# First layer norm's statistics and reciprocal deviation run two row tiles ahead of the attention output, with the VectorE and GpSimd semaphore counts renumbered

A Trainium2 kernel in raw Bass, reviewed for correctness before it was run.

## The reference

~~~python
import numpy as np
import jax
import jax.numpy as jnp
def _softmax(x, axis=-1):
    return jax.nn.softmax(x, axis=axis)
def _gelu(x):
    return jax.nn.gelu(x, approximate=True)
def _silu(x):
    return jax.nn.silu(x)
def _sigmoid(x):
    return jax.nn.sigmoid(x)
def _layernorm(x, axis=-1, eps=1e-05):
    m = jnp.mean(x, axis=axis, keepdims=True)
    v = jnp.var(x, axis=axis, keepdims=True)
    return (x - m) / jnp.sqrt(v + eps)
def _scatter_add(tgt, idx, src, axis=0):
    return tgt.at[idx].add(src)
def _segment_sum(src, seg, n):
    return jax.ops.segment_sum(src, seg, n)
kernel_name = 'mk_flamingo_gated_d1_seqx_r4_825e32'
def setup_inputs(seed: int=0):
    np.random.seed(seed)
    _w = jnp.asarray
    def _rec_inputs():
        import jax
        import jax.numpy as jnp
        _rk = jax.random.key(seed)
        x = 7.22e-05 + 1 * jax.random.normal(jax.random.fold_in(_rk, 1), (4, 512, 512), jnp.float32)
        _lenS = 512 - jax.random.randint(jax.random.fold_in(_rk, 7), (4,), 0, max(1, 512 // 4) + 1, jnp.int32)
        _lenS2 = 512 - jax.random.randint(jax.random.fold_in(_rk, 8), (4,), 0, max(1, 512 // 4) + 1, jnp.int32)
        _ctx_1024P = jax.random.normal(jax.random.fold_in(_rk, 11), (4, 16, 256), jnp.float32)
        _ctx_1024c = jax.random.dirichlet(jax.random.fold_in(_rk, 511), 0.3 * jnp.ones((16,), jnp.float32), (4, 512))
        _ctx_1024t = jnp.einsum('bsk,bkd->bsd', _ctx_1024c, _ctx_1024P)
        _ctx_1024t = _ctx_1024t * jax.lax.rsqrt(jnp.mean(jnp.square(_ctx_1024t)) + 1e-12) * 0.953939
        ctx_1024 = 2.81802e-05 + 1.00001 * (_ctx_1024t + 0.3 * jax.random.normal(jax.random.fold_in(_rk, 611), (4, 512, 256), jnp.float32))
        _g = jax.random.normal(jax.random.fold_in(_rk, 9001), (2, 1), jnp.float32)
        _g = jnp.sign(_g) * jnp.maximum(jnp.abs(_g), 1.0) + (_g == 0) * 1.0
        g_xattn = _g[0]
        g_ffn = _g[1]
        return (x, ctx_1024, g_xattn, g_ffn)
    x, ctx_1024, g_xattn, g_ffn = _rec_inputs()
    def _L0_xattn_setup():
        import jax, jax.numpy as jnp
        import numpy as np
        key = jax.random.key(seed)
        ks = jax.random.split(key, 6)
        B, L, N, C, D = (8, 128, 512, 256, 128)
        return {'teacher_logits': jax.random.normal(ks[0], (B, L, N), dtype=jnp.float32), 'teacher_features': jax.random.normal(ks[1], (B, N, C), dtype=jnp.float32), 'Wq': jax.random.normal(ks[2], (D, C), dtype=jnp.float32) * (1.0 / np.sqrt(C)), 'bq': jnp.zeros((D,), dtype=jnp.float32), 'Wk': jax.random.normal(ks[3], (D, C), dtype=jnp.float32) * (1.0 / np.sqrt(C)), 'bk': jnp.zeros((D,), dtype=jnp.float32)}
    _L0_xattn_all = _L0_xattn_setup()
    _L0_xattn_in = {k: v for k, v in _L0_xattn_all.items() if k in ('Wq', 'bq', 'Wk', 'bk')}
    del _L0_xattn_all
    def _L0_ffn_setup():
        import jax, jax.numpy as jnp
        import numpy as np
        D_MODEL = 512
        D_EXPERT = 2048
        EPS = 1e-08
        def ternary_quant(w):
            scale = jnp.mean(jnp.abs(w)) + EPS
            q = jnp.clip(jnp.round(w / scale), -1.0, 1.0) * scale
            return w + jax.lax.stop_gradient(q - w)
        key = jax.random.key(seed)
        k_x, k_up, k_gate, k_down = jax.random.split(key, 4)
        std_in = 1.0 / np.sqrt(D_MODEL)
        std_exp = 1.0 / np.sqrt(D_EXPERT)
        return {'x': jax.random.normal(k_x, (4, 512, D_MODEL), dtype=jnp.float32), 'W_up': jax.random.normal(k_up, (D_EXPERT, D_MODEL), dtype=jnp.float32) * std_in, 'W_gate': jax.random.normal(k_gate, (D_EXPERT, D_MODEL), dtype=jnp.float32) * std_in, 'W_down': jax.random.normal(k_down, (D_MODEL, D_EXPERT), dtype=jnp.float32) * std_exp}
    _L0_ffn_all = _L0_ffn_setup()
    _L0_ffn_in = {k: v for k, v in _L0_ffn_all.items() if k in ('W_up', 'W_gate', 'W_down')}
    del _L0_ffn_all
    return {'x': x, 'ctx_1024': ctx_1024, 'g_xattn': g_xattn, 'g_ffn': g_ffn, 'L0_xattn_Wq': _L0_xattn_in['Wq'], 'L0_xattn_bq': _L0_xattn_in['bq'], 'L0_xattn_Wk': _L0_xattn_in['Wk'], 'L0_xattn_bk': _L0_xattn_in['bk'], 'L0_ffn_W_up': _L0_ffn_in['W_up'], 'L0_ffn_W_gate': _L0_ffn_in['W_gate'], 'L0_ffn_W_down': _L0_ffn_in['W_down']}
def reference(x, ctx_1024, g_xattn, g_ffn, L0_xattn_Wq, L0_xattn_bq, L0_xattn_Wk, L0_xattn_bk, L0_ffn_W_up, L0_ffn_W_gate, L0_ffn_W_down):
    import jax
    import jax.numpy as jnp
    def _L0_xattn_ref(teacher_logits, teacher_features, Wq, bq, Wk, bk):
        import jax, jax.numpy as jnp
        import numpy as np
        query = jnp.einsum('bnc,dc->bnd', teacher_features, Wq) + bq
        key = jnp.einsum('bnc,dc->bnd', teacher_features, Wk) + bk
        energy = jnp.einsum('bnd,bmd->bnm', query, key)
        attention = jax.nn.softmax(energy, axis=-1)
        x_m = jnp.einsum('bln,bmn->blm', teacher_logits, attention)
        return x_m
    def _L0_ffn_ref(x, W_up, W_gate, W_down):
        import jax, jax.numpy as jnp
        import numpy as np
        D_MODEL = 512
        D_EXPERT = 2048
        EPS = 1e-08
        def ternary_quant(w):
            scale = jnp.mean(jnp.abs(w)) + EPS
            q = jnp.clip(jnp.round(w / scale), -1.0, 1.0) * scale
            return w + jax.lax.stop_gradient(q - w)
        wu = ternary_quant(W_up)
        wg = ternary_quant(W_gate)
        wd = ternary_quant(W_down)
        up = jnp.einsum('bsd,ed->bse', x, wu)
        gate = jnp.einsum('bsd,ed->bse', x, wg)
        hidden = jax.nn.silu(up) * gate
        return jnp.einsum('bse,de->bsd', hidden, wd)
    x = x + jnp.tanh(g_xattn[0]) * _L0_xattn_ref(_layernorm(x, axis=-1), ctx_1024, L0_xattn_Wq, L0_xattn_bq, L0_xattn_Wk, L0_xattn_bk)
    x = x + jnp.tanh(g_ffn[0]) * _L0_ffn_ref(_layernorm(x, axis=-1), L0_ffn_W_up, L0_ffn_W_gate, L0_ffn_W_down)
    return x
_drawn_inputs = setup_inputs
def setup_inputs(seed=0):
    import zlib
    import numpy as np
    out = dict(_drawn_inputs(seed))
    spreads = {'L0_xattn_bq': (0.0, 0.1), 'L0_xattn_bk': (0.0, 0.1)}
    factors = {}
    for name, (base, spread) in spreads.items():
        noise = np.random.default_rng([zlib.crc32(name.encode()), seed]).standard_normal(out[name].shape)
        drawn = base * np.exp(spread * noise) if base else spread * noise
        out[name] = jnp.asarray(drawn.astype(out[name].dtype))
    for name, factor in factors.items():
        out[name] = (out[name] * factor).astype(out[name].dtype)
    return out
~~~

## The kernel before

This version passed the check below.

~~~python
from contextlib import ExitStack
import concourse.bass as bass
from concourse import mybir
def gated_block_kernel(nc, x, xT, ctxT, wqkT, bqk, gates, wugT, wdT, out):
    F32, F16, BF16 = mybir.dt.float32, mybir.dt.float16, mybir.dt.bfloat16
    ALU, ACT, AX = mybir.AluOpType, mybir.ActivationFunctionType, mybir.AxisListType
    ds = bass.ds
    P = 128
    NB, ROWS, DM = x.shape
    NC = ctxT.shape[2]
    KD = DM // P
    NT = ROWS // P
    NE = wdT.shape[1]
    WCOLS = NE * KD * P
    NABS = 4
    ACOLS = WCOLS // NABS
    TCH = WCOLS // (2 * NT)
    LN_EPS, Q_EPS = 1e-5, 1e-8
    XS = 2.0 ** 10
    HS = 2.0 ** -3
    assert (NB, NT, KD, NE) == (4, 4, 4, 16) and DM * XS * XS < 65504.0 ** 2 and DM * DM * HS < 65504.0
    stack = ExitStack()
    with stack:
        def sb(name, shape, dt=F32):
            return stack.enter_context(nc.sbuf_tensor(name, shape, dt))
        def sem(name):
            return stack.enter_context(nc.semaphore(name))
        x_sb = sb("x_sb", [P, NB * NT * DM])
        xt_sb = sb("xt_sb", [P, NT, KD, P])
        xh = sb("xh", [P, NB * KD * ROWS], F16)
        xl = sb("xl", [P, NB * KD * ROWS], F16)
        w_st = sb("w_st", [P, 2 * WCOLS])
        t_ug = sb("t_ug", [P, 2 * WCOLS], BF16)
        NCTX, NQK, NAT = NC * ROWS, ROWS, KD * ROWS
        shared = sb("shared", [P, NCTX + 2 * NQK + 2 * NAT + 2 * DM])
        o = 0
        ctx_sb = shared[:, o:o + NCTX]; o += NCTX
        q_sb = shared[:, o:o + NQK]; o += NQK
        k_sb = shared[:, o:o + NQK]; o += NQK
        AT0 = o; o += 2 * NAT
        p_sb = [shared[:, o + j * DM:o + (j + 1) * DM] for j in range(2)]
        t_d = shared[:, 0:WCOLS // 2].bitcast(BF16)
        o = AT0 + NAT
        a_sb = [shared[:, o + j * ROWS:o + (j + 1) * ROWS] for j in range(2)]; o += 2 * ROWS
        h_sb = [shared[:, o + j * ROWS:o + (j + 1) * ROWS] for j in range(2)]; o += 2 * ROWS
        hh = [shared[:, o + j * ROWS // 2:o + (j + 1) * ROWS // 2].bitcast(F16) for j in range(2)]; o += ROWS
        hl = [shared[:, o + j * ROWS // 2:o + (j + 1) * ROWS // 2].bitcast(F16) for j in range(2)]; o += ROWS
        x2n = [sb(f"x2n{j}", [P, DM]) for j in range(2)]
        below = sb("below", [P, TCH], BF16)
        wqk = sb("wqk", [P, NC, 2, P])
        bqk_sb = sb("bqk_sb", [P, 2])
        gate_sb = sb("gate_sb", [P, 2])
        tanh_sb = sb("tanh_sb", [P, 2])
        ident = sb("ident", [P, P])
        mhalf = sb("mhalf", [P, 1])
        mone = sb("mone", [P, 1])
        nmax = sb("nmax", [P, NT])
        zsum = sb("zsum", [P, NT])
        rz = sb("rz", [P, NT])
        st1, mv1 = sb("st1", [P, NT, 6]), sb("mv1", [P, NT, 2])
        st2, mv2 = sb("st2", [P, NT, 6]), sb("mv2", [P, NT, 2])
        ve1, r1, tr1, km1 = (sb(n, [P, NT]) for n in ("ve1", "r1", "tr1", "km1"))
        ve2, r2 = sb("ve2", [P, NT]), sb("r2", [P, NT])
        wabs_all = sb("wabs", [P, 3 * 2 * NT])
        wabs = wabs_all[:, :].rearrange("p (m c) -> p m c", m=3)
        wabs_gate = wabs[:, 1, :]
        wred = sb("wred", [P, 3, 8])
        scale = sb("scale", [P, 3])
        thr = sb("thr", [P, 3])
        nthr = sb("nthr", [P, 3])
        su = sb("su", [P, 1])
        kap0, kap = sb("kap0", [P, 1]), sb("kap", [P, 1])
        c0, c1, c_out = sb("c0", [P, 1]), sb("c1", [P, 1]), sb("c_out", [P, 1])
        bank = [stack.enter_context(nc.psum_tensor(f"bank{j}", [P, 512], F32)) for j in range(8)]
        ps_q, ps_k = bank[0], bank[1]
        ps_e = bank[2:4]
        ps_x = bank[4:6]
        ps_pt, ps_x2t = bank[6], bank[7]
        ps_up, ps_gate = [bank[0], bank[2]], [bank[1], bank[3]]
        ps_o = bank[4:8]
        d_qk, d_gate, d_ctx, d_x, d_out = (sem(n) for n in ("d_qk", "d_gate", "d_ctx", "d_x", "d_out"))
        d_xt = [sem(f"d_xt{i}") for i in range(NT)]
        d_w = [[sem(f"d_w{m}{c}") for c in range(NABS)] for m in range(3)]
        s_id, s_const, s_tanh, s_abs, s_red, s_thr, s_coef = (
            sem(n) for n in ("s_id", "s_const", "s_tanh", "s_abs", "s_red", "s_thr", "s_coef"))
        s_proj, s_e, s_pt, s_xm, s_x2t = (sem(n) for n in ("s_proj", "s_e", "s_pt", "s_xm", "s_x2t"))
        s_qk, s_exp, s_at, s_y, s_xh = (sem(n) for n in ("s_qk", "s_exp", "s_at", "s_y", "s_xh"))
        s_max, s_rz, s_pn, s_bs, s_ln1, s_x1, s_ln2, s_x2n, s_xl = (
            sem(n) for n in ("s_max", "s_rz", "s_pn", "s_bs", "s_ln1", "s_x1", "s_ln2", "s_x2n", "s_xl"))
        s_below, s_below_d, s_tug, s_td = (sem(n) for n in ("s_below", "s_below_d", "s_tug", "s_td"))
        s_pool, s_r1, s_r2 = sem("s_pool"), sem("s_r1"), sem("s_r2")
        s_up, s_gt, s_dn, s_bank = (sem(n) for n in ("s_up", "s_gt", "s_dn", "s_bank"))
        s_a, s_hh, s_h, s_hl, s_out = (sem(n) for n in ("s_a", "s_hh", "s_h", "s_hl", "s_out"))
        def x_tile(b, i):
            return x_sb[:, ds(b * (NT * DM) + i * DM, DM)]
        def at_batch(b):
            return shared[:, ds((b % 2) * NAT + AT0, NAT)].rearrange("p (k m) -> p k m", k=KD)
        def ln_batch(t, b):
            return t[:, ds(b * (KD * ROWS), KD * ROWS)].rearrange("p (k t) -> p k t", k=KD)
        def hold(eng, s, value):
            eng.wait_ge(s, value)
            eng.nop(nofuse=True)
        block = stack.enter_context(nc.Block())
        @block.sync
        def _(sp):
            sp.dma_start(wqk[:, :, :, :], wqkT).then_inc(d_qk, 16)
            sp.dma_start(bqk_sb[:, :], bqk).then_inc(d_qk, 16)
            def load_ctx(b):
                sp.dma_start(ctx_sb, ctxT[ds(b, 1)].rearrange("b p c r -> p (b c r)")).then_inc(d_ctx, 16)
            def load_xt(b, i):
                sp.dma_start(xt_sb[:, i, :, :],
                             xT[ds(b, 1), i].rearrange("b p k t -> p (b k) t")).then_inc(d_xt[i], 16)
            load_ctx(0)
            sp.dma_start(gate_sb[:, :], gates).then_inc(d_gate, 16)
            for i in range(NT):
                load_xt(0, i)
            for c in range(NABS):
                if c == 1:
                    sp.wait_ge(s_proj, 2)
                    load_ctx(1)
                sp.dma_start(w_st[:, c * ACOLS:(c + 1) * ACOLS],
                             wugT[0][:, c * ACOLS:(c + 1) * ACOLS]).then_inc(d_w[0][c], 16)
            for c in range(NABS):
                sp.dma_start(w_st[:, WCOLS + c * ACOLS:WCOLS + (c + 1) * ACOLS],
                             wugT[1][:, c * ACOLS:(c + 1) * ACOLS]).then_inc(d_w[1][c], 16)
            with sp.Fori(0, NB - 2) as b:
                sp.wait_ge(s_proj, b * 2 + 4)
                load_ctx(b + 2)
                for i in range(NT):
                    sp.wait_ge(s_xm, b * NT + i + 1)
                    load_xt(b + 1, i)
            def load_down(c):
                sp.wait_ge(s_tug, 2 * c + 2)
                sp.dma_start(w_st[:, c * ACOLS:(c + 1) * ACOLS],
                             wdT.rearrange("p e n -> p (e n)")[:, c * ACOLS:(c + 1) * ACOLS]).then_inc(d_w[2][c], 16)
            load_down(0)
            load_down(1)
            for i in range(NT):
                sp.wait_ge(s_xm, (NB - 2) * NT + i + 1)
                load_xt(NB - 1, i)
                if i == 2:
                    load_down(2)
            load_down(3)
            with sp.Fori(0, NB) as b:
                for j in range(NT):
                    sp.wait_ge(s_out, b * NT + j + 1)
                    sp.dma_start(out[ds(b, 1), j * P:(j + 1) * P, :].rearrange("b p n -> p (b n)"),
                                 x_tile(b, j)).then_inc(d_out, 16)
            sp.wait_ge(d_out, 16 * NB * NT)
        @block.gpsimd
        def _(pool):
            def load_x(b):
                if b > 0:
                    pool.wait_ge(d_x, 16 * b)
                pool.dma_start(x_sb[:, b * NT * DM:(b + 1) * NT * DM].rearrange("p (i n) -> p i n", i=NT),
                               x[b].rearrange("(i p) n -> p i n", p=P)).then_inc(d_x, 16)
            pool.memset(ident[:, :], 0.0).then_inc(s_id, 1)
            pool.memset(mhalf[:, :], -0.5).then_inc(s_const, 1)
            pool.memset(mone[:, :], -1.0).then_inc(s_const, 1)
            pool.wait_ge(s_id, 1)
            pool.affine_select(out=ident[:, :], in_=ident[:, :], compare_op=ALU.not_equal, fill=1.0, base=0,
                               pattern=[[-1, P]], channel_multiplier=1).then_inc(s_id, 1)
            pool.wait_ge(d_qk, 32)
            load_x(0)
            reds = [0]
            def red(ins):
                reds[0] += 1
                ins.then_inc(s_red, 1)
                pool.wait_ge(s_red, reds[0])
            def weight_scale(m):
                pool.wait_ge(s_abs, (NABS, NABS + 2 * NT, 2 * NABS + 2 * NT)[m])
                if m == 1:
                    red(pool.tensor_tensor(wred[:, m, 0:4], wabs[:, m, 0:4], wabs[:, m, 4:8], ALU.add))
                four = wred[:, m, 0:4] if m == 1 else wabs[:, m, 0:4]
                red(pool.tensor_tensor(wred[:, m, 4:6], four[:, 0:2], four[:, 2:4], ALU.add))
                red(pool.tensor_tensor(wred[:, m, 6:7], wred[:, m, 4:5], wred[:, m, 5:6], ALU.add))
                red(pool.partition_all_reduce(wred[:, m, 7:8], wred[:, m, 6:7], P, bass.bass_isa.ReduceOp.add))
                red(pool.tensor_scalar(scale[:, m:m + 1], wred[:, m, 7:8], 1.0 / (P * WCOLS), Q_EPS, ALU.mult, ALU.add))
                red(pool.tensor_scalar(thr[:, m:m + 1], scale[:, m:m + 1], 0.5, 0.0, ALU.mult, ALU.add))
                pool.tensor_scalar(nthr[:, m:m + 1], scale[:, m:m + 1], -0.5, 0.0, ALU.mult, ALU.add).then_inc(s_thr, 1)
            CH = 5
            def rstd1(b, i):
                n = (b * NT + i) * CH
                hold(pool, s_ln1, b * NT + i + 1)
                pool.tensor_scalar(ve1[:, i:i + 1], mv1[:, i, 1:2], LN_EPS, 1.0, ALU.add, ALU.mult).then_inc(s_pool, 1)
                hold(pool, s_pool, n + 1)
                pool.tensor_tensor(r1[:, i:i + 1], ve1[:, i:i + 1], mhalf[:, :], ALU.pow).then_inc(s_pool, 1)
                hold(pool, s_pool, n + 2)
                pool.tensor_tensor(tr1[:, i:i + 1], r1[:, i:i + 1], tanh_sb[:, 0:1], ALU.mult).then_inc(s_pool, 1)
                hold(pool, s_pool, n + 3)
                pool.tensor_scalar(km1[:, i:i + 1], mv1[:, i, 0:1], tr1[:, i:i + 1], -1.0, ALU.mult, ALU.mult)\
                    .then_inc(s_r1, 1)
            def rstd2(b, i):
                n = (b * NT + i) * CH + 3
                hold(pool, s_ln2, b * NT + i + 1)
                pool.tensor_scalar(ve2[:, i:i + 1], mv2[:, i, 1:2], LN_EPS, XS ** -2, ALU.add, ALU.mult)\
                    .then_inc(s_pool, 1)
                hold(pool, s_pool, n + 1)
                pool.tensor_tensor(r2[:, i:i + 1], ve2[:, i:i + 1], mhalf[:, :], ALU.pow).then_inc(s_pool, 1)
                hold(pool, s_pool, n + 2)
                pool.nop().then_inc(s_r2, 1)
            pool.wait_ge(s_tanh, 1)
            pool.wait_ge(s_const, 2)
            rstd1(0, 0)
            load_x(1)
            def attention(b, first=False, last=False):
                for i in range(NT):
                    rstd2(b, i)
                    if i + 1 < NT:
                        rstd1(b, i + 1)
                    elif not last:
                        rstd1(b + 1, 0)
                    if first and i == 1:
                        load_x(2)
                    if last and i == 0:
                        weight_scale(1)
                if first:
                    load_x(3)
                    weight_scale(0)
                    red(pool.tensor_scalar(kap0[:, :], scale[:, 0:1], XS / HS, 0.0, ALU.mult, ALU.add))
                    red(pool.tensor_tensor(kap[:, :], kap0[:, :], mone[:, :], ALU.pow))
                    pool.tensor_scalar(su[:, :], scale[:, 0:1], 1.0 / XS, 0.0, ALU.mult, ALU.add).then_inc(s_coef, 1)
                if last:
                    weight_scale(2)
            attention(0, first=True)
            with pool.Fori(1, NB - 1) as b:
                attention(b)
            attention(NB - 1, last=True)
            red(pool.tensor_tensor(c0[:, :], scale[:, 0:1], scale[:, 1:2], ALU.mult))
            red(pool.tensor_scalar(c1[:, :], scale[:, 2:3], c0[:, :], 1.0 / HS, ALU.mult, ALU.mult))
            pool.tensor_tensor(c_out[:, :], c1[:, :], tanh_sb[:, 1:2], ALU.mult).then_inc(s_coef, 1)
        @block.tensor
        def _(pe):
            def project(b, m):
                if m == 0:
                    pe.wait_ge(d_ctx, (b + 1) * 16)
                for c in range(NC):
                    last = pe.matmul((ps_q, ps_k)[m][:, :], wqk[:, c, m, :], ctx_sb[:, c * ROWS:(c + 1) * ROWS],
                                     start=(c == 0), stop=(c == NC - 1))
                last.then_inc(s_proj, 1)
            def energy(b, i):
                if i == 0:
                    pe.wait_ge(s_qk, b * 2 + 2)
                if i >= 2:
                    pe.wait_ge(s_exp, b * NT + i - 1)
                pe.matmul(ps_e[i % 2][:, :], q_sb[:, i * P:(i + 1) * P], k_sb, start=True, stop=True).then_inc(s_e, 1)
            def transpose_p(b, i):
                pe.wait_ge(s_pn, b * NT + i + 1)
                pe.wait_ge(s_at, b * NT + i)
                for k in range(KD):
                    last = pe.transpose(ps_pt[:, k * P:(k + 1) * P], p_sb[i % 2][:, k * P:(k + 1) * P], ident[:, :])
                last.then_inc(s_pt, 1)
            def mix(b, i):
                if i == 0:
                    pe.wait_ge(s_at, b * NT + NT)
                pe.wait_ge(d_xt[i], (b + 1) * 16)
                if not (isinstance(b, int) and b * NT + i < 2):
                    pe.wait_ge(s_x1, b * NT + i - 1)
                at = at_batch(b)
                for k in range(KD):
                    last = pe.matmul(ps_x[i % 2][:, :], xt_sb[:, i, k, :], at[:, k, :],
                                     start=(k == 0), stop=(k == KD - 1))
                last.then_inc(s_xm, 1)
            def transpose_x(g, i):
                pe.wait_ge(s_x2n, g + 1)
                pe.wait_ge(s_xl, g)
                for k in range(KD):
                    last = pe.transpose(ps_x2t[:, k * P:(k + 1) * P], x2n[i % 2][:, k * P:(k + 1) * P], ident[:, :])
                last.then_inc(s_x2t, 1)
            pe.wait_ge(d_qk, 32)
            pe.wait_ge(s_id, 2)
            project(0, 0)
            project(0, 1)
            energy(0, 0)
            energy(0, 1)
            for i in range(NT - 1):
                if i == NT - 2:
                    project(1, 0)
                transpose_p(0, i)
                if i + 2 < NT:
                    energy(0, i + 2)
            def attention(b, first=False, last=False):
                if not (first or last):
                    project(b + 1, 0)
                if not (first or last):
                    transpose_x(b * NT - 2, NT - 2)
                transpose_p(b, NT - 1)
                if not last:
                    project(b + 1, 1)
                for i in range(NT):
                    mix(b, i)
                    if last:
                        transpose_x(b * NT + i - 2, (i - 2) % NT)
                    if not last:
                        if i == 0:
                            energy(b + 1, 0)
                            energy(b + 1, 1)
                        else:
                            transpose_p(b + 1, i - 1)
                        if i in (1, 2):
                            energy(b + 1, i + 1)
                    if not last and not (first and i == 0) and i < NT - 1:
                        transpose_x(b * NT + i - 1, i - 1)
            attention(0, first=True)
            with pe.Fori(1, NB - 1) as b:
                attention(b)
            attention(NB - 1, last=True)
            def up_gate(b, e, par, free=True, head=False, between=None):
                if free:
                    pe.wait_ge(s_h, b * NE + e - 1)
                hi, lo = ln_batch(xh, b), ln_batch(xl, b)
                for m, (ps, done) in enumerate(((ps_up, s_up), (ps_gate, s_gt))):
                    if head and m == 1:
                        pe.wait_ge(s_tug, e + (WCOLS // TCH + 1))
                    for k in range(KD):
                        w = t_ug[:, ds(e * (KD * P) + (m * WCOLS + k * P), P)]
                        pe.matmul(ps[par][:, :], w, hi[:, k, :], start=(k == 0), stop=False)
                        last = pe.matmul(ps[par][:, :], w, lo[:, k, :], start=False, stop=(k == KD - 1))
                    last.then_inc(done, 1)
                    if m == 0 and between:
                        between()
            def down(b, e, par, first=False, last=False, head=False):
                if head:
                    pe.wait_ge(s_td, e + 1)
                pe.wait_ge(s_hl, b * NE + e + 1)
                w = t_d[:, ds(e * DM, DM)]
                for j in range(NT):
                    if first and not head:
                        pe.wait_ge(s_out, b * NT + j - (NT - 1))
                    pe.matmul(ps_o[j][:, :], hh[par][:, j * P:(j + 1) * P], w, start=first, stop=False)
                    ins = pe.matmul(ps_o[j][:, :], hl[par][:, j * P:(j + 1) * P], w, start=False, stop=last)
                    if last:
                        ins.then_inc(s_bank, 1)
                    elif j == NT - 1:
                        ins.then_inc(s_dn, 1)
            def ffn(b, head=False, tail=False):
                up_gate(b, 1, 1, free=not head, head=head)
                down(b, 0, 0, first=True, head=head)
                with pe.Fori(1, NE // 2) as r:
                    up_gate(b, r * 2, 0, head=head)
                    down(b, r * 2 - 1, 1, head=head)
                    up_gate(b, r * 2 + 1, 1, head=head)
                    down(b, r * 2, 0, head=head)
                if not tail:
                    up_gate(b + 1, 0, 0)
                down(b, NE - 1, 1, last=True, head=head)
            up_gate(0, 0, 0, free=False, head=True, between=lambda: transpose_x(NB * NT - 2, NT - 2))
            transpose_x(NB * NT - 1, NT - 1)
            ffn(0, head=True)
            with pe.Fori(1, NB - 1) as b:
                ffn(b)
            ffn(NB - 1, tail=True)
        @block.scalar
        def _(act):
            def sum_abs(m, c):
                act.wait_ge(d_w[m][c], 16)
                cols = slice(c * ACOLS, (c + 1) * ACOLS)
                junk = (t_d if m == 2 else t_ug)[:, cols]
                act.activation(junk, w_st[:, cols], ACT.Abs, accum_out=wabs[:, m, c:c + 1]).then_inc(s_abs, 1)
            def sum_abs_gate(chunk):
                cols = ds(chunk * TCH + WCOLS, TCH)
                act.activation(t_ug[:, cols], w_st[:, cols], ACT.Abs,
                               accum_out=wabs_gate[:, ds(chunk, 1)]).then_inc(s_abs, 1)
            def bias_qk(b, m):
                if m == 0 and not (isinstance(b, int) and b == 0):
                    act.wait_ge(s_e, b * NT)
                act.wait_ge(s_proj, b * 2 + m + 1)
                act.activation((q_sb, k_sb)[m], (ps_q, ps_k)[m][:, :], ACT.Identity,
                               bias=bqk_sb[:, m:m + 1]).then_inc(s_qk, 1)
            def exp_row(b, i):
                if not (isinstance(b, int) and b * NT + i < 2):
                    act.wait_ge(s_pt, b * NT + i - 1)
                act.wait_ge(s_max, b * NT + i + 1)
                act.activation(p_sb[i % 2], ps_e[i % 2][:, :], ACT.Exp, bias=nmax[:, i:i + 1],
                               accum_out=zsum[:, i:i + 1]).then_inc(s_exp, 1)
            def norm_p(b, i):
                act.wait_ge(s_rz, b * NT + i + 1)
                act.activation(p_sb[i % 2], p_sb[i % 2], ACT.Copy, scale=rz[:, i:i + 1]).then_inc(s_pn, 1)
            def copy_at(b, i):
                act.wait_ge(s_pt, b * NT + i + 1)
                act.activation(at_batch(b)[:, :, i * P:(i + 1) * P],
                               ps_pt[:, :].rearrange("p (k m) -> p k m", k=KD), ACT.Copy).then_inc(s_at, 1)
            def scale_mix(b, i):
                act.wait_ge(s_xm, b * NT + i + 1)
                act.wait_ge(s_r1, b * NT + i + 1)
                act.activation(ps_x[i % 2][:, :], ps_x[i % 2][:, :], ACT.Identity, bias=km1[:, i:i + 1],
                               scale=tr1[:, i:i + 1]).then_inc(s_y, 1)
            def high_x(b, i, g):
                act.wait_ge(s_x2t, g + 1)
                act.activation(ln_batch(xh, b)[:, :, i * P:(i + 1) * P],
                               ps_x2t[:, :].rearrange("p (k t) -> p k t", k=KD), ACT.Copy).then_inc(s_xh, 1)
            act.wait_ge(d_gate, 16)
            act.activation(tanh_sb[:, :], gate_sb[:, :], ACT.Tanh).then_inc(s_tanh, 1)
            act.wait_ge(d_qk, 32)
            bias_qk(0, 0)
            bias_qk(0, 1)
            exp_row(0, 0)
            exp_row(0, 1)
            norm_p(0, 0)
            norm_p(0, 1)
            for i in range(NT - 1):
                copy_at(0, i)
                if i + 2 < NT:
                    exp_row(0, i + 2)
                    norm_p(0, i + 2)
            def attention(b, first=False, last=False):
                if not last:
                    bias_qk(b + 1, 0)
                if not (first or last):
                    high_x(b - 1, NT - 2, b * NT - 2)
                copy_at(b, NT - 1)
                if not last:
                    bias_qk(b + 1, 1)
                for i in range(NT):
                    scale_mix(b, i)
                    if last:
                        high_x(b if i > 1 else b - 1, (i - 2) % NT, b * NT + i - 2)
                    if not last:
                        if i == 0:
                            exp_row(b + 1, 0)
                            exp_row(b + 1, 1)
                        else:
                            copy_at(b + 1, i - 1)
                        if i in (1, 2):
                            exp_row(b + 1, i + 1)
                        if 0 < i < NT - 1:
                            high_x(b, i - 1, b * NT + i - 1)
                    if i == 0 and not (first or last):
                        high_x(b - 1, NT - 1, b * NT - 1)
                    if not last and i == 0:
                        norm_p(b + 1, 0)
                        norm_p(b + 1, 1)
                    if not last and i == 1:
                        norm_p(b + 1, 2)
                    if not last and i == NT - 1:
                        norm_p(b + 1, NT - 1)
                    if first:
                        sum_abs(0, i)
                    elif not last:
                        sum_abs_gate(b * NT + (i - NT))
                    else:
                        sum_abs(2, i)
            attention(0, first=True)
            for c in range(NABS):
                act.wait_ge(d_w[1][c], 16)
            with act.Fori(1, NB - 1) as b:
                attention(b)
            attention(NB - 1, last=True)
            high_x(NB - 1, NT - 2, NB * NT - 2)
            high_x(NB - 1, NT - 1, NB * NT - 1)
            def silu(b, e, par, head=False):
                act.wait_ge(s_up, b * NE + e + 1)
                if not head:
                    act.wait_ge(s_h, b * NE + e - 1)
                act.activation(a_sb[par], ps_up[par][:, :], ACT.Silu, scale=su[:, :]).then_inc(s_a, 1)
            def high_h(b, e, par, head=False):
                act.wait_ge(s_h, b * NE + e + 1)
                if isinstance(e, int) and e == 1 and not head:
                    act.wait_ge(s_bank, b * NT)
                elif isinstance(e, int) and e == 0 and not head:
                    act.wait_ge(s_dn, b * (NE - 1))
                elif not isinstance(e, int):
                    act.wait_ge(s_dn, b * (NE - 1) + e - 1)
                act.activation(hh[par], h_sb[par], ACT.Copy).then_inc(s_hh, 1)
            def ffn(b, head=False):
                for e in range(2):
                    silu(b, e, e, head)
                    high_h(b, e, e, head)
                with act.Fori(1, NE // 2) as r:
                    for e in range(2):
                        silu(b, r * 2 + e, e)
                        high_h(b, r * 2 + e, e)
            act.wait_ge(s_coef, 1)
            ffn(0, head=True)
            with act.Fori(1, NB) as b:
                ffn(b)
        @block.vector
        def _(dve):
            def row_max(b, i):
                dve.wait_ge(s_e, b * NT + i + 1)
                dve.tensor_reduce(nmax[:, i:i + 1], ps_e[i % 2][:, :], AX.X, ALU.max, negate=True).then_inc(s_max, 1)
            def row_rsum(b, i):
                hold(dve, s_exp, b * NT + i + 1)
                dve.reciprocal(rz[:, i:i + 1], zsum[:, i:i + 1]).then_inc(s_rz, 1)
            def stats1(b, i):
                if i == 0:
                    hold(dve, d_x, (b + 1) * 16)
                dve.bn_stats(st1[:, i, :], x_tile(b, i)).then_inc(s_bs, 1)
            def aggregate1(b, i):
                hold(dve, s_bs, (b * NT + i) * 2 + 1)
                dve.bn_aggr(mv1[:, i, :], st1[:, i, :]).then_inc(s_ln1, 1)
            def make_x1(b, i):
                hold(dve, s_y, b * NT + i + 1)
                dve.tensor_tensor(x_tile(b, i), ps_x[i % 2][:, :], x_tile(b, i), ALU.add).then_inc(s_x1, 1)
            def stats2(b, i):
                hold(dve, s_x1, b * NT + i + 1)
                dve.bn_stats(st2[:, i, :], x_tile(b, i)).then_inc(s_bs, 1)
            def aggregate2(b, i):
                hold(dve, s_bs, (b * NT + i) * 2 + 2)
                dve.bn_aggr(mv2[:, i, :], st2[:, i, :]).then_inc(s_ln2, 1)
            def norm_x1(b, i):
                if not (isinstance(b, int) and b * NT + i < 2):
                    dve.wait_ge(s_x2t, b * NT + i - 1)
                hold(dve, s_r2, b * NT + i + 1)
                dve.tensor_scalar(x2n[i % 2][:, :], x_tile(b, i), mv2[:, i, 0:1], r2[:, i:i + 1],
                                  ALU.subtract, ALU.mult).then_inc(s_x2n, 1)
            def low_x(b, i, g):
                hold(dve, s_xh, g + 1)
                cols = slice(i * P, (i + 1) * P)
                dve.tensor_tensor(ln_batch(xl, b)[:, :, cols], ps_x2t[:, :].rearrange("p (k t) -> p k t", k=KD),
                                  ln_batch(xh, b)[:, :, cols], ALU.subtract).then_inc(s_xl, 1)
            def is_below(at, n, m, tmp, done):
                dve.tensor_scalar(tmp, w_st[:, ds(at, n)], nthr[:, m:m + 1], None, ALU.is_lt).then_inc(done, 1)
            def is_above_less(dst, at, n, m, tmp, done):
                dve.scalar_tensor_tensor(dst, w_st[:, ds(at, n)], thr[:, m:m + 1], tmp,
                                         ALU.is_gt, ALU.subtract).then_inc(done, 1)
            def up_below(chunk):
                is_below(chunk * TCH, TCH, 0, below[:, :], s_below)
            def up_ternary(chunk):
                hold(dve, s_below, chunk + 1)
                is_above_less(t_ug[:, ds(chunk * TCH, TCH)], chunk * TCH, TCH, 0, below[:, :], s_tug)
            def ternary_gate(e):
                hold(dve, s_tug, e + WCOLS // TCH)
                is_below(e * DM + WCOLS, DM, 1, below[:, 0:DM], s_below)
                hold(dve, s_below, e + WCOLS // TCH + 1)
                is_above_less(t_ug[:, ds(e * DM + WCOLS, DM)], e * DM + WCOLS, DM, 1, below[:, 0:DM], s_tug)
            def ternary_down(e):
                is_below(e * DM, DM, 2, below[:, DM:2 * DM], s_below_d)
                hold(dve, s_below_d, e + 1)
                is_above_less(t_d[:, ds(e * DM, DM)], e * DM, DM, 2, below[:, DM:2 * DM], s_td)
            row_max(0, 0)
            row_max(0, 1)
            for i in range(NT):
                row_rsum(0, i)
                if i + 2 < NT:
                    row_max(0, i + 2)
            stats1(0, 0)
            aggregate1(0, 0)
            def attention(b, first=False, last=False):
                for i in range(NT):
                    nb, ni = (b, i + 1) if i + 1 < NT else (b + 1, 0)
                    more = not (last and i == NT - 1)
                    if i == 0 and not (first or last):
                        low_x(b - 1, NT - 2, b * NT - 2)
                    make_x1(b, i)
                    if not last and i == 0:
                        row_max(b + 1, 0)
                    if not last and i < NT - 1:
                        row_max(b + 1, i + 1)
                    stats2(b, i)
                    if more:
                        stats1(nb, ni)
                    aggregate2(b, i)
                    if more:
                        aggregate1(nb, ni)
                    if not last and i == 0:
                        row_rsum(b + 1, 0)
                    if not last and i < NT - 1:
                        row_rsum(b + 1, i + 1)
                    if last:
                        low_x(b if i > 1 else b - 1, (i - 2) % NT, b * NT + i - 2)
                    if not last and 0 < i < NT - 1:
                        low_x(b, i - 1, b * NT + i - 1)
                    if i == 0 and not (first or last):
                        low_x(b - 1, NT - 1, b * NT - 1)
                    if not (first or last):
                        up_below(b * NT + (i - NT))
                    norm_x1(b, i)
                    if not (first or last):
                        up_ternary(b * NT + (i - NT))
                    if last and i in (1, 2):
                        if i == 1:
                            dve.wait_ge(s_thr, 2)
                        ternary_gate(i - 1)
            attention(0, first=True)
            dve.wait_ge(s_thr, 1)
            with dve.Fori(1, NB - 1) as b:
                attention(b)
            attention(NB - 1, last=True)
            low_x(NB - 1, NT - 2, NB * NT - 2)
            low_x(NB - 1, NT - 1, NB * NT - 1)
            def make_h(b, e, par, head=False):
                if not head:
                    dve.wait_ge(s_hh, b * NE + e - 1)
                dve.wait_ge(s_gt, b * NE + e + 1)
                hold(dve, s_a, b * NE + e + 1)
                dve.scalar_tensor_tensor(h_sb[par], a_sb[par], kap[:, :], ps_gate[par][:, :],
                                         ALU.mult, ALU.mult).then_inc(s_h, 1)
            def low_h(b, e, par):
                hold(dve, s_hh, b * NE + e + 1)
                dve.tensor_tensor(hl[par], h_sb[par], hh[par], ALU.subtract).then_inc(s_hl, 1)
            def ffn(b, head=False):
                def pair(e0, end=False):
                    for j in range(2):
                        e = e0 + j
                        make_h(b, e, j, head and isinstance(e0, int) and e0 == 0)
                        low_h(b, e, j)
                        if head and not (end and j == 1):
                            ternary_down(e + 1)
                        if head and not end:
                            ternary_gate(e + 2)
                pair(0)
                with dve.Fori(1, NE // 2 - 1) as r:
                    pair(r * 2)
                pair(NE - 2, end=True)
                for j in range(NT):
                    hold(dve, s_bank, b * NT + j + 1)
                    if head and j == 0:
                        dve.wait_ge(s_coef, 2)
                    dve.scalar_tensor_tensor(x_tile(b, j), ps_o[j][:, :], c_out[:, :], x_tile(b, j),
                                             ALU.mult, ALU.add).then_inc(s_out, 1)
            dve.wait_ge(s_thr, 3)
            ternary_down(0)
            ffn(0, head=True)
            with dve.Fori(1, NB) as b:
                ffn(b)
def kernel(x, ctx_1024, g_xattn, g_ffn, L0_xattn_Wq, L0_xattn_bq, L0_xattn_Wk, L0_xattn_bk,
           L0_ffn_W_up, L0_ffn_W_gate, L0_ffn_W_down):
    import numpy as np
    import concourse.bacc as bacc
    from concourse.bass_utils import run_bass_kernel_spmd
    P = 128
    f = np.ascontiguousarray
    x, ctx = np.asarray(x), np.asarray(ctx_1024)
    NB, T, D = x.shape
    C = ctx.shape[2]
    E = L0_ffn_W_up.shape[0]
    def in_chunks(w):
        return np.asarray(w).reshape(E // P, P, D // P, P).transpose(3, 0, 2, 1).reshape(P, -1)
    wqk = np.stack([np.asarray(L0_xattn_Wq).T, np.asarray(L0_xattn_Wk).T], 1)
    arrays = {
        "x": f(x),
        "xT": f(x.reshape(NB, T // P, P, D // P, P).transpose(0, 1, 4, 3, 2)),
        "ctxT": f(ctx.reshape(NB, T, C // P, P).transpose(0, 3, 2, 1)),
        "wqkT": f(wqk.reshape(C // P, P, 2, P).transpose(1, 0, 2, 3)),
        "bqk": f(np.stack([np.asarray(L0_xattn_bq), np.asarray(L0_xattn_bk)], 1)),
        "gates": f(np.broadcast_to(np.stack([np.asarray(g_xattn)[0], np.asarray(g_ffn)[0]])[None, :], (P, 2))),
        "wugT": f(np.stack([in_chunks(L0_ffn_W_up), in_chunks(L0_ffn_W_gate)])),
        "wdT": f(np.asarray(L0_ffn_W_down).T.reshape(E // P, P, D).transpose(1, 0, 2)),
    }
    nc = bacc.Bacc("TRN2", target_bir_lowering=False, num_devices=1)
    aps = [nc.dram_tensor(f"in_{n}", a.shape, mybir.dt.from_np(a.dtype), kind="ExternalInput").ap()
           for n, a in arrays.items()]
    out = nc.dram_tensor("out", (NB, T, D), mybir.dt.float32, kind="ExternalOutput").ap()
    gated_block_kernel(nc, *aps, out)
    r = run_bass_kernel_spmd(nc, [{f"in_{n}": a for n, a in arrays.items()}], core_ids=[0])
    return r.results[0]["out"]
~~~

## The change

The version computes the first layer norm's mean, variance and folded scale and bias two row tiles before they are needed, where the previous version ran one tile ahead. ScalarE's `scale_mix` should then find `tr1` and `km1` ready and not wait on the VectorE to GpSimd chain. Tiles 0 and 1 are handled before the attention loop, and each step then prepares tile g+2. The wait values on `s_bs` and `s_pool` are renumbered for the longer lead and for the shorter last batch.

~~~diff
--- before.py
+++ after.py
@@ -177,11 +177,10 @@
                 red(pool.partition_all_reduce(wred[:, m, 7:8], wred[:, m, 6:7], P, bass.bass_isa.ReduceOp.add))
                 red(pool.tensor_scalar(scale[:, m:m + 1], wred[:, m, 7:8], 1.0 / (P * WCOLS), Q_EPS, ALU.mult, ALU.add))
                 red(pool.tensor_scalar(thr[:, m:m + 1], scale[:, m:m + 1], 0.5, 0.0, ALU.mult, ALU.add))
                 pool.tensor_scalar(nthr[:, m:m + 1], scale[:, m:m + 1], -0.5, 0.0, ALU.mult, ALU.add).then_inc(s_thr, 1)
-            CH = 5
             def rstd1(b, i):
-                n = (b * NT + i) * CH
+                n = 3 * i if isinstance(b, int) and b == 0 and i < 2 else (b * NT + i) * 5 - 2
                 hold(pool, s_ln1, b * NT + i + 1)
                 pool.tensor_scalar(ve1[:, i:i + 1], mv1[:, i, 1:2], LN_EPS, 1.0, ALU.add, ALU.mult).then_inc(s_pool, 1)
                 hold(pool, s_pool, n + 1)
                 pool.tensor_tensor(r1[:, i:i + 1], ve1[:, i:i + 1], mhalf[:, :], ALU.pow).then_inc(s_pool, 1)
@@ -189,10 +188,10 @@
                 pool.tensor_tensor(tr1[:, i:i + 1], r1[:, i:i + 1], tanh_sb[:, 0:1], ALU.mult).then_inc(s_pool, 1)
                 hold(pool, s_pool, n + 3)
                 pool.tensor_scalar(km1[:, i:i + 1], mv1[:, i, 0:1], tr1[:, i:i + 1], -1.0, ALU.mult, ALU.mult)\
                     .then_inc(s_r1, 1)
-            def rstd2(b, i):
-                n = (b * NT + i) * CH + 3
+            def rstd2(b, i, final=False):
+                n = (b * NT + i) * 5 + 6 - (3 if final else 0)
                 hold(pool, s_ln2, b * NT + i + 1)
                 pool.tensor_scalar(ve2[:, i:i + 1], mv2[:, i, 1:2], LN_EPS, XS ** -2, ALU.add, ALU.mult)\
                     .then_inc(s_pool, 1)
                 hold(pool, s_pool, n + 1)
@@ -201,16 +200,17 @@
                 pool.nop().then_inc(s_r2, 1)
             pool.wait_ge(s_tanh, 1)
             pool.wait_ge(s_const, 2)
             rstd1(0, 0)
+            rstd1(0, 1)
             load_x(1)
             def attention(b, first=False, last=False):
                 for i in range(NT):
-                    rstd2(b, i)
-                    if i + 1 < NT:
-                        rstd1(b, i + 1)
+                    rstd2(b, i, final=last and i == NT - 1)
+                    if i + 2 < NT:
+                        rstd1(b, i + 2)
                     elif not last:
-                        rstd1(b + 1, 0)
+                        rstd1(b + 1, i + 2 - NT)
                     if first and i == 1:
                         load_x(2)
                     if last and i == 0:
                         weight_scale(1)
@@ -486,18 +486,19 @@
                 if i == 0:
                     hold(dve, d_x, (b + 1) * 16)
                 dve.bn_stats(st1[:, i, :], x_tile(b, i)).then_inc(s_bs, 1)
             def aggregate1(b, i):
-                hold(dve, s_bs, (b * NT + i) * 2 + 1)
+                early = isinstance(b, int) and b == 0 and i < 2
+                hold(dve, s_bs, i + 1 if early else (b * NT + i) * 2)
                 dve.bn_aggr(mv1[:, i, :], st1[:, i, :]).then_inc(s_ln1, 1)
             def make_x1(b, i):
                 hold(dve, s_y, b * NT + i + 1)
                 dve.tensor_tensor(x_tile(b, i), ps_x[i % 2][:, :], x_tile(b, i), ALU.add).then_inc(s_x1, 1)
             def stats2(b, i):
                 hold(dve, s_x1, b * NT + i + 1)
                 dve.bn_stats(st2[:, i, :], x_tile(b, i)).then_inc(s_bs, 1)
-            def aggregate2(b, i):
-                hold(dve, s_bs, (b * NT + i) * 2 + 2)
+            def aggregate2(b, i, n):
+                hold(dve, s_bs, n)
                 dve.bn_aggr(mv2[:, i, :], st2[:, i, :]).then_inc(s_ln2, 1)
             def norm_x1(b, i):
                 if not (isinstance(b, int) and b * NT + i < 2):
                     dve.wait_ge(s_x2t, b * NT + i - 1)
@@ -533,14 +534,15 @@
             for i in range(NT):
                 row_rsum(0, i)
                 if i + 2 < NT:
                     row_max(0, i + 2)
-            stats1(0, 0)
-            aggregate1(0, 0)
+            for i in range(2):
+                stats1(0, i)
+                aggregate1(0, i)
             def attention(b, first=False, last=False):
                 for i in range(NT):
-                    nb, ni = (b, i + 1) if i + 1 < NT else (b + 1, 0)
-                    more = not (last and i == NT - 1)
+                    nb, ni = (b, i + 2) if i + 2 < NT else (b + 1, i + 2 - NT)
+                    more = not (last and i + 2 >= NT)
                     if i == 0 and not (first or last):
                         low_x(b - 1, NT - 2, b * NT - 2)
                     make_x1(b, i)
                     if not last and i == 0:
@@ -549,9 +551,9 @@
                         row_max(b + 1, i + 1)
                     stats2(b, i)
                     if more:
                         stats1(nb, ni)
-                    aggregate2(b, i)
+                    aggregate2(b, i, NB * NT * 2 if last and i == NT - 1 else (b * NT + i) * 2 + 3)
                     if more:
                         aggregate1(nb, ni)
                     if not last and i == 0:
                         row_rsum(b + 1, 0)
~~~

## The check

The check is the build for the chip, then a run in the instruction-level simulator with its race detector on. The run must end, and the outputs must be finite and agree with the reference within bounds. The ways it can end:

A. it passes
B. a data race: two accesses to the same memory (SBUF, PSUM or DRAM) that nothing orders, a PSUM bank conflict among them
C. a semaphore race: a wait that different increments can meet, or an increment or clear that is not ordered with a wait and can change what the wait sees
D. deadlock or hang: instructions wait on each other for ever, whether the build finds the cycle, the simulator stops, or the run times out
E. NaN or inf turns up in an output or on the way
F. wrong values: finite, but they differ from the reference by more than the check allows
G. a read of memory that was never written or still holds another tile's data, or an access out of bounds
H. the build refuses the kernel: no space, an operand or instruction that the hardware rules do not allow, or a check of the builder such as low-precision accumulation
I. the chip stops the program with an error

## The review, before the run

Write g = b*NT + i, from 0 to 15.

**`s_bs` counts (VectorE).** The prologue runs `stats1(0,0)` (count 1, waited as 1), then `stats1(0,1)` (count 2, waited as `i + 1` = 2). Step g then raises the count to 2g+3 with `stats2` and to 2g+4 with `stats1` of tile g+2.
- `aggregate2` waits for `(b * NT + i) * 2 + 3` = 2g+3, which matches.
- `aggregate1` of tile g+2 waits for `(b * NT + i) * 2` = 2(g+2) = 2g+4, which matches. Tile (1,0), reached from b=0, i=2, is not `early` and waits for 8, which is right at g=2.
- In the last batch `more = not (last and i + 2 >= NT)` drops `stats1` at g=14 and g=15. Steps 0 to 13 leave 30. `stats2(14)` makes 31 and the wait is 31. `stats2(15)` makes 32 and the wait is `NB * NT * 2` = 32.

**`s_pool` counts (GpSimd).** `rstd1` adds 3 and `rstd2` adds 2.
- The prologue uses n = 0 and n = 3, ending at 6.
- Step g starts at 6+5g, and `rstd2` uses n = 5g+6. `rstd1` of tile g+2 uses 5(g+2)-2 = 5g+8, the count after `rstd2`.
- At entry to the `Fori`, b=1 has count 26 and n = 26.
- At g=14 the count is 76 and n is 76, with no `rstd1` after it. At g=15 the count is 78 and `final` gives 75+6-3 = 78.

These end cases deserve the least trust, since any slip there is a hang or an early read. They all close.

**Reuse of the four slots.** `aggregate1` of tile g+2 overwrites the `mv1` column of tile g-2. GpSimd's last read of that column is `km1` of tile g-2, which increments `s_r1`. `scale_mix` waits on `s_r1` and increments `s_y`, and `make_x1` holds on `s_y` before this `aggregate1`.

The `tr1` and `km1` columns read by `scale_mix(g-2)` are rewritten by `rstd1` of tile g+2. That call holds on `s_ln1` ≥ g+3, which VectorE reaches only after `make_x1(g)` has held on `s_y` ≥ g+1. Four columns are enough for a lead of two. `st1` is read and rewritten only by VectorE, with the same chain in between.

**Orderings that became weaker.** `s_r1` ≥ g+1 used to imply that VectorE had reached step g-1; it now implies only step g-2.
- The `ps_x` banks do not depend on that: `mix` waits on `s_x1` ≥ g-1 before overwriting the bank of tile g-2, and `scale_mix` waits on `s_xm`.
- `zsum` and `rz` are ordered by `s_rz` and `s_exp`, and `nmax` by `s_max` and `s_exp`.
- `ps_x2t` is ordered by `s_xh` and `s_xl`, and `p_sb` by `s_pt`.

No bank gains an unordered pair of engines.

**Loads of x.** `stats1(b+1, 0)` now runs at i=2, still under `hold(dve, d_x, (b + 1) * 16)`. `stats1(b+1, 1)` follows it in program order. `load_x(1)` now sits after `rstd1(0, 1)`, which needs only the VectorE prologue. `load_x(2)` is issued after GpSimd's g=1 and needed at VectorE's g=6. `load_x(3)` is issued after GpSimd's g=3 and needed at g=10. Each load waits for the previous one, so counts on `d_x` are unambiguous.

**Deadlock.** `rstd2(g)` follows `rstd1(g+1)`, which needs `aggregate1` from VectorE step g-1. VectorE's `norm_x1(g)` needs `rstd2(g)`, which needs `aggregate2(g)`, issued earlier in the same step. `weight_scale(0)` waits for four `sum_abs` calls, whose `scale_mix` needs from GpSimd `rstd1` up to tile 3 and `rstd2` up to tile 1, all issued earlier. `weight_scale(1)` at g=12 needs ScalarE through batch 2. No cycle appears.

**Build.** `CH` has no remaining use. Subtraction on loop expressions is already used elsewhere (`b * NT - 2`). The only new dynamic slice is `x_tile(b + 1, 1)`, whose end is at most 3*2048+1024 = 7168 of 8192 columns. One extra live address register on VectorE is a small risk.

**Numerics.** The operations and operands are the same; only their order in time moves.

Chances: A 93%, B 2%, C 1%, D 2%, E 0.3%, F 0.5%, G 0.2%, H 0.8%, I 0.2%.
Forecast: A

## The result

The version passed the check.

## An earlier try

An earlier version of this change deadlocked:

~~~text
DeadlockException: Deadlock detected!
simulate(): machine quiescent with 6 timeline(s) still parked — deadlock:
  core 0 I-2072: parked on SemWait { wait: SyncWait { sync_type: semaphore, id: 132, ant_name: Some("s_x2t"), wait_mode: sem_ge_imm, wait_value: Some(16), wait_reg: None }, receive_overhead_ns: 8 }
  core 0 I-2074: parked on DeviceAcquire { device: Engine { engine: Activation, component: WAIT_STAGE }, role: OTHER, parts: DeviceParts { mask: 65535, mode: 0 } }
  core 0 I-2682: parked on SemWait { wait: SyncWait { sync_type: semaphore, id: 153, ant_name: Some("s_r2"), wait_mode: sem_ge_imm, wait_value: Some(16), wait_reg: None }, receive_overhead_ns: 11 }
  core 0 I-3027: parked on SemWait { wait: SyncWait { sync_type: semaphore, id: 162, ant_name: Some("s_out"), wait_mode: sem_ge_reg, wait_value: None, wait_reg: Some("SP_tmp_148") }, receive_overhead_ns: 0 }
  core 0 I-573: parked on SemWait { wait: SyncWait { sync_type: semaphore, id: 151, ant_name: Some("s_pool"), wait_mode: sem_ge_imm, wait_value: Some(82), wait_reg: None }, receive_overhead_ns: 8 }
[cut]
~~~

From that version to this one:

~~~diff
--- before.py
+++ after.py
@@ -189,8 +189,8 @@
                 hold(pool, s_pool, n + 3)
                 pool.tensor_scalar(km1[:, i:i + 1], mv1[:, i, 0:1], tr1[:, i:i + 1], -1.0, ALU.mult, ALU.mult)\
                     .then_inc(s_r1, 1)
-            def rstd2(b, i):
-                n = (b * NT + i) * 5 + 6
+            def rstd2(b, i, final=False):
+                n = (b * NT + i) * 5 + 6 - (3 if final else 0)
                 hold(pool, s_ln2, b * NT + i + 1)
                 pool.tensor_scalar(ve2[:, i:i + 1], mv2[:, i, 1:2], LN_EPS, XS ** -2, ALU.add, ALU.mult)\
                     .then_inc(s_pool, 1)
@@ -205,7 +205,7 @@
             load_x(1)
             def attention(b, first=False, last=False):
                 for i in range(NT):
-                    rstd2(b, i)
+                    rstd2(b, i, final=last and i == NT - 1)
                     if i + 2 < NT:
                         rstd1(b, i + 2)
                     elif not last:
~~~

## Which parts matter

Each of these was run through the same check:

- the change without its part at lines 181 to 183 (from `CH = 5`) of the kernel before: deadlocked ("DeadlockException: Deadlock detected! / simulate(): machine quiescent with 7 timeline(s) still parked — deadlock: /   core 0 I-1778: parked on SemWait { wait: SyncWait { sync_type: semaphore, id: 152, ant_name: Some("s_r1"), wait_mode: sem_ge_imm, wait_value: Some(2), wait_reg: None }, receive_overhead_ns: 8 }")
- the change without its part at lines 205 to 212 (from `load_x(1)`) of the kernel before: deadlocked ("DeadlockException: Deadlock detected! / simulate(): machine quiescent with 7 timeline(s) still parked — deadlock: /   core 0 I-1766: parked on SemWait { wait: SyncWait { sync_type: semaphore, id: 152, ant_name: Some("s_r1"), wait_mode: sem_ge_imm, wait_value: Some(2), wait_reg: None }, receive_overhead_ns: 8 }")

## Why

Write g = b*NT + i, from 0 to 15. The renumbered waits decide this change. Each must be at least the count that the same engine reaches with the instruction whose result is needed, and at most the count of the increments placed before the wait. A wait above that count can never be met, because the next increment lies behind it in the same stream.

**`s_pool` on GpSimd.** `rstd1` adds 3 and `rstd2` adds 2, and no other engine raises this semaphore.
- The prologue calls `rstd1(0, 0)` and `rstd1(0, 1)` and ends at 6.
- Step g from 0 to 13 starts at 6+5g, which `(b * NT + i) * 5 + 6` gives. The following `rstd1` of tile g+2 uses 5(g+2)-2 = 5g+8, which is the count after `rstd2`.
- Step 14 starts at 76 and has no `rstd1` behind it. Step 15 therefore starts at 78, not 81, and `- (3 if final else 0)` gives 78.

**The earlier try decides the last case.** Its `n` for g=15 was 81. GpSimd issues the `ve2` instruction, which raises the count to 79, and then holds on n+1 = 82. The next increment, on the `r2` instruction, stands after that hold, so GpSimd waits on itself.

The message shows `s_pool` with `wait_value: Some(82)`. VectorE's `norm_x1(3, 3)` waits for `s_r2` 16, which the `pool.nop()` after the stuck hold would raise. ScalarE's last `high_x` waits for `s_x2t` 16. That comes from a transpose that first needs `s_x2n` 16, and so needs the same `norm_x1`.

**The two parts left out agree with the count.**
- With the old `n` in `rstd1`, `rstd1(0, 1)` has n = 5. The count goes from 3 to 4 and the hold wants 6. `s_r1` stays at 1, and ScalarE's `scale_mix(0, 1)` waits for 2, which is the wait printed.
- Without the new call order, the prologue ends at 3. `rstd2(0, 0)` has n = 6, raises the count to 4 and holds on 7. `rstd1(0, 1)` comes after it, so `s_r1` again stays at 1, and the same wait is printed.

In both left-out runs the printed text shows only ScalarE's wait. The stuck GpSimd hold is worked out from the code.

**`s_bs` on VectorE.** The prologue ends at 2. Step g reaches 2g+3 with `stats2` and 2g+4 with `stats1` of tile g+2. These are the values that `aggregate2` and `aggregate1` wait for. Steps 14 and 15 drop `stats1`: step 14 waits for 31, and step 15 waits for `NB * NT * 2` = 32, the total. Without that case it would wait for 33 and never pass (not run). A wait set one too low would let `bn_aggr` start before its `bn_stats` had finished (not run).

**The four-column buffers.** `aggregate1` of tile g+2 reuses the `mv1` column of tile g-2. It comes after `make_x1(g)`, which holds on `s_y` ≥ g+1. `scale_mix` raises `s_y` only after `s_r1` ≥ g+1, so `km1` of tile g-2 has been computed. `rstd1` of tile g+2 rewrites `tr1` and `km1` only after `s_ln1` ≥ g+3, behind the same `make_x1(g)`. The pass with the race detector on agrees with this.

**Not settled.** No printed run leaves out a VectorE part, and none shortens the buffers. No timing is shown, so whether the longer lead helps is open.

## On a chip

No run shown is on a chip, and no time is given, so both the chip result and the gain from a two-tile lead stay open. The Trainium skill's page on VectorE says that a same-engine read after a write with no semaphore between them can return stale data on trn2. Here the code's `hold(dve, s_bs, ...)` stands between each `bn_stats` and its `bn_aggr`.

## The review in hindsight

The review forecast A and was right. The deciding step was the last batch counted on its own: "At g=15 the count is 78 and `final` gives 75+6-3 = 78." That is the place where the earlier try held on 82 and hung. It also singled out these end cases as the ones deserving "the least trust, since any slip there is a hang or an early read", and the runs bear out the hang.

The prologue numbers, "n = 0 and n = 3, ending at 6", are the ones that the two left-out parts break. The argument on slot reuse, through `s_y` and `s_r1`, holds line by line. No real flaw stands out.

## What to carry to other kernels

When a software pipeline is given a longer lead, recount every cumulative wait at the prologue, at entry to the loop and in each step of the drain. Each extra tile of lead takes the early stage's increments out of one more step at the end. A wait on a semaphore that only the waiting engine raises must not exceed the count of increments placed before it, or that engine stops on itself. When a hang is reported on several engines, look first for a hold that no instruction outside its own stream can satisfy; the other waits may only follow from it.
